# A change to a kernel

A Trainium2 kernel in Tile. Each change is traced through the code before it is run; then its result is given, and at the end why.

## The inputs

From the reference program:

~~~python
kernel_name = 'mk_recurrent_d1_jaxref_r4_6749d9'
~~~

The reference program's inputs, by name, type and shape:

~~~text
L0_attn_x: float32 [8, 512, 512]
L0_attn_Wq: float32 [512, 512]
L0_attn_bq: float32 [512]
L0_attn_Wk: float32 [512, 512]
L0_attn_bk: float32 [512]
L0_attn_Wv: float32 [512, 512]
L0_attn_bv: float32 [512]
L0_attn_Wo: float32 [512, 512]
L0_attn_bo: float32 [512]
L0_ffn_SU_ug: float32 [512]
L0_ffn_SU_dp: float32 [2048]
L0_ffn_Wscale_ug: float32 [4096]
L0_ffn_Wscale_dp: float32 [512]
L0_ffn_W_up: float32 [2048, 512]
L0_ffn_W_gate: float32 [2048, 512]
L0_ffn_W_down: float32 [512, 2048]
~~~

## The kernel

This version passes the check below. Parts that the changes do not touch are left out, as marked.

~~~python
from contextlib import ExitStack, contextmanager
import concourse.bass as bass
import concourse.tile as tile
from concourse import mybir
from concourse.masks import make_identity
from concourse._compat import with_exitstack
F32 = mybir.dt.float32
AF = mybir.ActivationFunctionType
ALU = mybir.AluOpType
PSUM = bass.MemoryType.PSUM
DRAM = bass.MemoryType.DRAM
P1, P2, P7, P3, P4, P5, P6 = range(7)
@with_exitstack
def kernel_body(
# ... lines 15 to 17 left out
    wq_t: bass.AP,
    wk_t: bass.AP,
    wv_t: bass.AP,
    wo_t: bass.AP,
    wup_t: bass.AP,
    wgate_t: bass.AP,
    wdown_t: bass.AP,
    cols: bass.AP,
    bo: bass.AP,
    wscale_dp: bass.AP,
    out: bass.AP,
):
    nc = tc.nc
    P = 128
    B, L, D = x.shape
    FF = wup_t.shape[1]
    KD = D // P
    NT = L // P
    NF = FF // P
    NG = NF // 2
    NU = NG // 2
    H = L // 2
    EPS = 1e-5
    QSCALE = 32 ** -0.5
    const = ctx.enter_context(tc.tile_pool(name="const", bufs=1))
    xop = ctx.enter_context(tc.tile_pool(name="xop", bufs=1))
    hop = ctx.enter_context(tc.tile_pool(name="hop", bufs=2))
    wpool = ctx.enter_context(tc.tile_pool(name="wpool", bufs=4))
    xin = ctx.enter_context(tc.tile_pool(name="xin", bufs=1))
    t8 = ctx.enter_context(tc.tile_pool(name="t8", bufs=6))
    snap = ctx.enter_context(tc.tile_pool(name="snap", bufs=6))
    small = ctx.enter_context(tc.tile_pool(name="small", bufs=2))
    ps = ctx.enter_context(tc.tile_pool(name="ps", bufs=2, space=PSUM))
    dram = ctx.enter_context(tc.tile_pool(name="dram", bufs=1, space=DRAM))
    @contextmanager
    def background(behind=150):
        at = tc.cur_priority
        tc.cur_priority = at + behind
        yield
        tc.cur_priority = at
    cols_sb = const.tile([P, cols.shape[1]], F32, tag="cols", name="cols_sb")
    offs = {}
    at = 0
    for name, n in (
        ("bq", KD), ("bk", KD), ("bv", KD), ("su_ug", KD),
        ("su_dp", NF), ("w_up", NF), ("w_gate", NF),
    ):
        offs[name] = at
# ... lines 66 to 73 stand in the diff
    su_ug = const.tile([P, KD], F32, tag="su_ug", name="su_ug")
    su_dp = const.tile([P, NF], F32, tag="su_dp", name="su_dp")
    def load_x(b, t=None, parts=1):
        if t is None:
            t = xin.tile([P, 3, 7, P], F32, tag="x", name=f"x_{b}")
            t = t.rearrange("p c s e -> p (c s e)")[:, : NT * D].rearrange("p (n d) -> p n d", n=NT)
        n = NT // parts
        for i in range(0, NT, n):
            nc.sync.dma_start(
                t[:, i : i + n], x[b, i * P : (i + n) * P, :].rearrange("(n p) d -> p n d", p=P)
            )
        return t
    def layernorm(b, xt, parts=1):
        n = NT // parts
        for i in range(0, NT, n):
            mv = small.tile([P, n, 2], F32, tag="mv", name=f"mv_{b}_{i}")
            for t in range(n):
                st = small.tile([P, 6], F32, tag="st", name=f"st_{b}_{i}_{t}")
                nc.vector.bn_stats(st, xt[:, i + t, :])
                nc.vector.bn_aggr(mv[:, t, :], st)
            rstd = small.tile([P, n], F32, tag="rstd", name=f"rstd_{b}_{i}")
            nc.vector.tensor_scalar(rstd, mv[:, :, 1], EPS, None, ALU.add)
            nc.scalar.activation(rstd, rstd, AF.Sqrt)
            nc.vector.reciprocal(rstd, rstd)
            for t in range(n):
                nc.vector.tensor_scalar(
                    xt[:, i + t, :], xt[:, i + t, :], mv[:, t, 0:1], rstd[:, t : t + 1],
                    ALU.subtract, ALU.mult,
                )
    def transposed(b, xt, xo):
        s = b % 2
        for t in range(NT):
            pt = ps.tile([P, KD, P], F32, tag="t", name=f"pt_{b}_{t}")
            for c in range(KD):
                nc.tensor.transpose(pt[:, c, :], xt[:, t, c * P : (c + 1) * P], ident)
            q = 2 * (t // 2)
            o = xo[:, :, q : q + 2, t % 2 * P : t % 2 * P + P]
            if s == 0:
                nc.scalar.copy(o[:, P1 : P2 + 1], pt.rearrange("p (h j) t -> p h j t", h=2))
            else:
                b12, b22 = pt[:, 0:2], pt[:, 2:4]
                nc.scalar.copy(o[:, P3], b22)
                nc.vector.tensor_tensor(o[:, P5], b12, o[:, P1], ALU.subtract)
                nc.vector.tensor_tensor(o[:, P6], b22, o[:, P5], ALU.subtract)
                nc.vector.tensor_tensor(o[:, P7], o[:, P3], b12, ALU.subtract)
        if s == 1:
            o = xo[:, :, 0:4]
            nc.vector.tensor_tensor(o[:, P4], o[:, P2], o[:, P6], ALU.subtract)
    def inner_tokens(xo):
        nc.vector.tensor_tensor(xo[:, :, P5], xo[:, :, P7], xo[:, :, P1], ALU.subtract)
        nc.vector.tensor_tensor(xo[:, :, P6], xo[:, :, P3], xo[:, :, P5], ALU.subtract)
        nc.vector.tensor_tensor(xo[:, :, P4], xo[:, :, P2], xo[:, :, P6], ALU.subtract)
    def inner_t3(xo, factors):
        for i in factors:
            nc.vector.tensor_tensor(xo[:, i, P7], xo[:, i, P3], xo[:, i, P7], ALU.subtract)
    def encode_tokens(eng, o):
        eng.tensor_tensor(o[..., P5, :], o[..., P7, :], o[..., P1, :], ALU.subtract)
        eng.tensor_tensor(o[..., P6, :], o[..., P3, :], o[..., P5, :], ALU.subtract)
# ... lines 132 to 141 stand in the diff
        return wpool.tile([P, 2, 7, P], F32, tag="w", name=f"w_{name}")
    def keep_w(name, w):
        d = dram.tile([P, 2 * 7 * P], F32, tag=f"d_{name}", name=f"d_{name}")
        nc.sync.dma_start(d, w.rearrange("p j s e -> p (j s e)"))
# ... lines 146 to 157 stand in the diff
        for a in range(2):
            tiles = src[:, c0 + a * dc : c0 + a * dc + P].rearrange("(n p) e -> p n e", p=P)
            for b in range(2):
                n = n0 + b * dn
# ... lines 162 to 167 stand in the diff
        d = inner[u][:, :, ("gate", "up").index(m)]
        def store(c, t):
            nc.sync.dma_start(d[:, :, c, :], t)
        store(P1, w0[:, 0])
        store(P2, w0[:, 1])
        store(P4, w1[:, 1])
        t = xin.tile([P, 3, 7, P], F32, tag="x", name=f"s_{m}_{u}")
        nc.vector.tensor_tensor(t[:, 0], w1[:, 0], w1[:, 1], ALU.add)
        store(P5, t[:, 0])
        nc.vector.tensor_tensor(t[:, 1], t[:, 0], w0[:, 0], ALU.subtract)
        store(P6, t[:, 1])
        nc.vector.tensor_tensor(t[:, 2], w0[:, 1], t[:, 1], ALU.subtract)
        store(P3, t[:, 2])
        def s3():
            with background():
                nc.vector.tensor_tensor(t[:, 0], w0[:, 0], w1[:, 0], ALU.subtract)
                store(P7, t[:, 0])
        at(7, s3)
    agenda = []
    now = [0, 0]
    def at(place, fn):
        agenda.append((now[0] + place, now[1], fn))
        now[1] += 1
    def advance(n):
        now[0] += n
        while agenda and min(agenda)[0] < now[0]:
            step = min(agenda, key=lambda e: e[:2])
            agenda.remove(step)
            step[2]()
    def drain():
# ... lines 198 to 208 stand in the diff
                    start=(first and k == 0), stop=(k == n - 1), skip_group_check=True,
                )
        def snapshot(what, i):
# ... lines 212 to 274 stand in the diff
        sums = {}
        def product(p, i, first):
            for lane in range(2):
                nc.tensor.matmul(
                    p[:, lane], w[:, lane, i, :], x[:, i, :],
                    start=(first and lane == 0), stop=True, skip_group_check=True,
                )
        def read(what, m, q):
            s = snap.tile([P, 2, H], F32, tag="s", name=f"{what}_{name}")
            if add is None:
                nc.scalar.copy(s, px)
            else:
                nc.vector.tensor_tensor(s, px, add[:, m, :, q], ALU.add)
            return s
        def p1():
            product(px, P1, True)
            sums["a"] = read("sa", 0, 0)
        def p2():
            product(py, P2, True)
            nc.vector.tensor_tensor(out[:, 0, :, 0], sums["a"], py, ALU.add)
        def p7():
            product(pz, P7, True)
        def p6():
            product(px, P6, False)
            sums["b"] = read("sb", 1, 0)
        def p5():
            product(px, P5, False)
            sums["c"] = read("sc", 1, 1)
            nc.vector.tensor_tensor(out[:, 1, :, 1], sums["c"], pz, ALU.add)
        def p3():
            product(px, P3, False)
            if add is None:
                nc.scalar.copy(out[:, 0, :, 1], px)
            else:
                nc.vector.tensor_tensor(out[:, 0, :, 1], px, add[:, 0, :, 1], ALU.add)
        def p4():
            product(pz, P4, False)
            nc.vector.tensor_tensor(out[:, 1, :, 0], sums["b"], pz, ALU.add)
            if done:
                done()
        for place, fn in ((0, p1), (2, p2), (3, p7), (4, p6), (8, p5), (12, p3), (13, p4)):
            at(place, fn)
        advance(7)
    def x_rhs(xo):
        return lambda k, i: xo[:, i, k : k + 3 : 2, :]
    def attention(p, xo, get_w):
        co = hop.tile([P, 2, 7, L], F32, tag="h", name=f"co_{p}")
        def project(m, g, then):
            w = get_w(m, g)
            r = t8.tile([P, 2, 2, L], F32, tag="t", name=f"{m}_{p}_{g}")
            b = (col("b" + m, g), col("b" + m, g + 2))
            def whole(px):
                nc.scalar.activation(r[:, 0, 1], px, AF.Identity, bias=b[0])
                then(r)
            group(
                f"{m}_{p}_{g}", [w[:, 0], w[:, 1]], x_rhs(xo),
                (r[:, 0, 0], r[:, 1, 0], r[:, 1, 1]), whole, b,
            )
        def elu_plus_one(r, name):
            neg = t8.tile([P, 2, 2, L], F32, tag="t", name=f"neg_{name}")
            for h in range(2):
                nc.scalar.activation(neg[:, h], r[:, h], AF.Relu, scale=-1.0)
                nc.scalar.activation(neg[:, h], neg[:, h], AF.Exp, scale=-1.0)
                nc.vector.scalar_tensor_tensor(r[:, h], r[:, h], 1.0, neg[:, h], ALU.add, ALU.max)
        def heads(g):
            phi = {}
            def with_k(k):
                phi["k"] = k
                elu_plus_one(k, f"k_{p}_{g}")
            def with_v(v):
                k = phi["k"]
                for h in range(2):
                    nc.gpsimd.tensor_tensor(v[:, h], v[:, h], k[:, h], ALU.mult)
                    for s in range(2):
                        nc.vector.tensor_tensor_scan(
                            k[:, h, s], ones.to_broadcast([P, L]), v[:, h, s], 0.0, ALU.mult, ALU.add
                        )
            def with_q(q):
                k = phi["k"]
                elu_plus_one(q, f"q_{p}_{g}")
                for h in range(2):
                    nc.vector.scalar_tensor_tensor(
                        co[:, g, h : h + 3 : 2, :], k[:, h], QSCALE, q[:, h], ALU.mult, ALU.mult
                    )
                encode_tokens(nc.gpsimd, co[:, g])
            project("k", g, with_k)
            project("v", g, with_v)
            project("q", g, with_q)
        for g in range(2):
# ... lines 364 to 390 stand in the diff
        def with_gate(px):
            nc.scalar.activation(g[:, 0, 0], g[:, 0, 0], AF.Silu, scale=col("w_gate", f))
            nc.scalar.activation(g[:, 0, 1], px, AF.Silu, scale=col("w_gate", f))
            nc.scalar.activation(g[:, 1], g[:, 1], AF.Silu, scale=col("w_gate", f + NG))
        group(
            f"gate_{p}_{f}", [w[:, 0], w[:, 1]], x_rhs(xo),
            (g[:, 0, 0], g[:, 1, 0], g[:, 1, 1]), with_gate,
        )
        return g
    def up(p, f, g, xo, ho, get_w):
        w = get_w("up", f)
        r = t8.tile([P, 2, 2, L], F32, tag="t", name=f"u_{p}_{f}")
        def with_up(px):
            nc.gpsimd.tensor_tensor(ho[:, P1], g[:, 0, 0], r[:, 0, 0], ALU.mult)
            nc.vector.tensor_tensor(ho[:, P7], g[:, 0, 1], px, ALU.mult)
            nc.gpsimd.tensor_tensor(ho[:, P2 : P3 + 1 : 2], g[:, 1], r[:, 1], ALU.mult)
            encode_tokens(nc.gpsimd, ho)
        group(
            f"up_{p}_{f}", [w[:, 0], w[:, 1]], x_rhs(xo),
            (r[:, 0, 0], r[:, 1, 0], r[:, 1, 1]), with_up,
        )
    def hidden_unit(p, u, xo, ho, get_w, last):
        def new(name):
            return t8.tile([P, 2, 2, 2, H], F32, tag="t", name=f"{name}_{p}_{u}")
        def outer(i, out, add=None, done=None):
            w = get_w("gu", (u, i))
            block_product(f"gu_{p}_{u}_{i}", w, xo[:, i], out, add, done)
        def whole(t, lane):
            return t[:, :, lane].rearrange("p m q t -> p m (q t)")
        def sub(eng, c, a, b):
            eng.tensor_tensor(ho[:, :, c], ho[:, :, a], ho[:, :, b], ALU.subtract)
        def gated(t, a, s, eng):
            g = whole(t, 0)
            for m in range(2):
                nc.scalar.activation(g[:, m], g[:, m], AF.Silu, scale=col("w_gate", u + m * NU + a * NG))
            eng.tensor_tensor(ho[:, :, (P1, P7, P2, P3)[2 * a + s]], g, whole(t, 1), ALU.mult)
        eng = nc.vector if last else nc.gpsimd
        ra, rv, ru1 = new("a"), new("v"), new("u1")
        rest = {}
        def with_u1():
            rest["u3"] = r = new("u3")
            for m in range(2):
                nc.gpsimd.tensor_tensor(r[:, m], ru1[:, m], rv[:, m], ALU.add)
        def with_r():
            for m in range(2):
                nc.gpsimd.tensor_tensor(rv[:, m], rv[:, m], rr[:, m], ALU.add)
            gated(rv, 1, 1, nc.gpsimd)
        def with_c12():
            gated(rest["u3"], 0, 1, eng)
            sub(eng, P5, P7, P1)
            sub(eng, P6, P3, P5)
            sub(eng, P7, P3, P7)
        def with_c21():
            gated(ru1, 1, 0, eng)
            sub(eng, P4, P2, P6)
        outer(P1, ra)
        outer(P5, rv)
        outer(P6, ru1, ra, with_u1)
        outer(P2, ra, ra, lambda: gated(ra, 0, 0, nc.gpsimd))
        rr = new("r")
        outer(P7, rr, ru1, with_r)
        while "u3" not in rest:
# ... lines 453 to 501 stand in the diff
        eng.tensor_tensor(d[:, :, 0], s[:, :, 0], s[:, :, 1], ALU.add)
        eng.tensor_tensor(d[:, :, 1], s[:, :, 0], s[:, :, 1], ALU.subtract)
    def folded_w(name, src, f):
        w = raw_w(f"{name}_{f}", src, 0, 2, 1, f * P, NG * P)
        places = (slice(P1, P7 + 1, 2), slice(P2, P4 + 1, 3))
        rs = []
        def butterflies():
            t = t8.tile([P, 2, 2, 2, 2, P], F32, tag="t", name=f"r_{name}_{f}")
            r2, r = t[:, 0], t[:, 1]
            rs.append(r)
            a, b = (w[:, :, place, :] for place in places)
            nc.vector.tensor_tensor(r2[:, 0], a, b, ALU.add)
            nc.vector.tensor_tensor(r2[:, 1], a, b, ALU.subtract)
            nc.vector.tensor_tensor(r[:, :, 0], r2[:, :, 0], r2[:, :, 1], ALU.add)
            nc.vector.tensor_tensor(r[:, :, 1], r2[:, :, 0], r2[:, :, 1], ALU.subtract)
        def fold():
            for b in range(2):
                p = ps.tile([P, 2, 2, P], F32, tag="t", name=f"pw_{name}_{f}_{b}")
                tc.keep_in_program_order(
                    nc.tensor.matmul(
                        p.rearrange("p j a e -> p (j a e)"), had,
                        rs[0][:, b].rearrange("p j a e -> p (j a e)"), start=True, stop=True,
                    )
                )
                for j in range(2):
                    nc.scalar.activation(
                        w[:, j, places[b], :], p[:, j], AF.Copy, scale=su_ug[:, 2 * b + j : 2 * b + j + 1]
                    )
            encode_weights(nc.vector, w)
            folded[name, f] = w
            if f >= NU:
                with background():
                    inner_w(name, f - NU, folded[name, f - NU], w)
        return w, [(10, butterflies), (5, fold)]
    folded = {}
    wd_f = dram.tile([FF, D], F32, tag="wd_f", name="wd_f")
# ... lines 538 to 543 stand in the diff
        butterfly(nc.vector, r, r2, 1)
        return r
    def fold_down(o, r):
        for a in range(NF // 4):
            p = ps.tile([P, 4, P], F32, tag="t", name=f"pwd_{o}_{a}")
            tc.keep_in_program_order(
                nc.tensor.matmul(
                    p.rearrange("p c e -> p (c e)"), had,
                    r[:, 4 * a : 4 * a + 4].rearrange("p c e -> p (c e)"), start=True, stop=True,
                )
            )
            for c in range(4):
                nc.scalar.activation(
# ... lines 557 to 583 stand in the diff
        for u in range(NU):
            if p == 0:
                queue += [(p, m, f) for m in ("gate", "up") for f in (u, u + NU)]
# ... lines 587 to 602 stand in the diff
        key, w, steps = ahead.pop(0)
        assert key == (m, g), (key, m, g)
# ... lines 605 to 611 stand in the diff
                at(last[key] - now[0], step)
        return w
    xs = [
        load_x(b, hop.tile([P, 2, 7, D], F32, tag="h", name=f"x_{b}")[:, 0, :NT], parts=2)
# ... lines 616 to 625 stand in the diff
        s = src.rearrange("p (a t h) -> p a t h", t=2, h=1 << i)
        d = dst.rearrange("p (a t h) -> p a t h", t=2, h=1 << i)
        nc.gpsimd.tensor_tensor(d[:, :, 0, :], s[:, :, 0, :], s[:, :, 1, :], ALU.add)
        nc.gpsimd.tensor_tensor(d[:, :, 1, :], s[:, :, 0, :], s[:, :, 1, :], ALU.subtract)
        src = dst
    xo = xop.tile([P, 7, 7, H], F32, tag="xo", name="xo_0")
    for b in range(2):
        layernorm(b, xs[b], parts=2)
# ... lines 634 to 652 stand in the diff
                inner_tokens(xo)
        co = attention(p, xo, get_w)
        if p:
            inner_t3(xo, (P1, P5, P6, P2, P7))
            at(9, lambda: inner_t3(xo, (P3, P4)))
        more = p + 1 < B // 2
        hos = []
        def next_x():
            xs = [load_x(2 * p + 2), load_x(2 * p + 3)]
            for s in range(2):
                layernorm(2 * p + 2 + s, xs[s])
            return xs
# ... lines 665 to 673 stand in the diff
            else:
                ho = hop.tile([P, 2, 7, L], F32, tag="h", name=f"ho_{p}_{u}")
                hidden_unit(p, u, xo, ho, get_w, u % 2 == 1)
                if u == 0:
                    project_out(p, co, get_w)
            hos.append(ho)
# ... lines 680 to 699 stand in the diff
    import concourse.bacc as bacc
    from concourse.bass_utils import run_bass_kernel_spmd
    a = {k[3:]: np.asarray(v) for k, v in inputs.items()}
    def columns(v):
        return v.reshape(-1, 128).T
    laid = {
        "x": a["attn_x"],
        "wq_t": a["attn_Wq"].T,
        "wk_t": a["attn_Wk"].T,
        "wv_t": a["attn_Wv"].T,
        "wo_t": a["attn_Wo"].T,
        "wup_t": a["ffn_W_up"].T,
        "wgate_t": a["ffn_W_gate"].T,
        "wdown_t": a["ffn_W_down"].T,
        "cols": np.concatenate(
            [
                columns(a[n])
                for n in (
                    "attn_bq", "attn_bk", "attn_bv", "ffn_SU_ug", "ffn_SU_dp", "ffn_Wscale_ug",
                )
            ],
            axis=1,
        ),
        "bo": a["attn_bo"],
        "wscale_dp": a["ffn_Wscale_dp"],
    }
    nc = bacc.Bacc("TRN2", target_bir_lowering=False, num_devices=1)
    arrays, args = {}, []
    for name, v in laid.items():
        v = np.ascontiguousarray(v)
        arrays[f"in_{name}_dram"] = v
        args.append(
            nc.dram_tensor(f"in_{name}_dram", v.shape, mybir.dt.from_np(v.dtype), kind="ExternalInput").ap()
        )
    args.append(nc.dram_tensor("out_0_dram", _OUT, F32, kind="ExternalOutput").ap())
    with tile.TileContext(nc) as tc:
        kernel_body(tc, *args)
    r = run_bass_kernel_spmd(nc, [arrays], core_ids=[0])
    return r.results[0]["out_0_dram"]
~~~

## The check

Each version is built for the chip and then run in the instruction-level simulator with its race detector on. The run must end, and the outputs must be finite and agree with the reference within bounds. A version can fail by a data race, a semaphore race, a deadlock, NaN or inf, wrong values, a read of memory that it has not written, or a refusal by the build. The simulator fills memory that was never written with NaN and refuses most reads of bytes that still belong to an earlier tile. Tile gives a tile its slot at its first write; tiles of one tag take their slots in the order in which the code first writes them, while other ready work may be reordered; a deadlock over slots is found when the kernel is built.

## Change 1, to the kernel above

~~~diff
--- before.py
+++ after.py
@@ -66,8 +66,8 @@
         at += n
     def col(name, i, n=1):
         return cols_sb[:, offs[name] + i : offs[name] + i + n]
-    bo_c = const.tile([P, KD], F32, tag="bo_c", name="bo_c")
-    wsc_c = const.tile([P, KD], F32, tag="wsc_c", name="wsc_c")
+    bo_r = const.tile([P, D], F32, tag="bo_r", name="bo_r")
+    wsc_r = const.tile([P, P], F32, tag="wsc_r", name="wsc_r")
     ident = const.tile([P, P], F32, tag="ident", name="ident")
     had = const.tile([P, P], F32, tag="had", name="had")
     ones = const.tile([P, 1], F32, tag="ones", name="ones")
@@ -132,10 +132,11 @@
         eng.tensor_tensor(o[..., P4, :], o[..., P2, :], o[..., P6, :], ALU.subtract)
         eng.tensor_tensor(o[..., P7, :], o[..., P3, :], o[..., P7, :], ALU.subtract)
     def encode_weights(eng, w):
-        eng.tensor_tensor(w[:, :, P5, :], w[:, :, P7, :], w[:, :, P4, :], ALU.add)
-        eng.tensor_tensor(w[:, :, P6, :], w[:, :, P5, :], w[:, :, P1, :], ALU.subtract)
-        eng.tensor_tensor(w[:, :, P3, :], w[:, :, P2, :], w[:, :, P6, :], ALU.subtract)
-        eng.tensor_tensor(w[:, :, P7, :], w[:, :, P1, :], w[:, :, P7, :], ALU.subtract)
+        w = w.rearrange("p j s e -> p s j e") if len(w.shape) == 4 else w
+        eng.tensor_tensor(w[:, P5], w[:, P7], w[:, P4], ALU.add)
+        eng.tensor_tensor(w[:, P6], w[:, P5], w[:, P1], ALU.subtract)
+        eng.tensor_tensor(w[:, P3], w[:, P2], w[:, P6], ALU.subtract)
+        eng.tensor_tensor(w[:, P7], w[:, P1], w[:, P7], ALU.subtract)
     kept = {}
     inner = {}
     def new_w(name):
@@ -146,12 +147,18 @@
         kept[name] = d
         return w
     def stream_w(name):
-        w = new_w(name)
-        if isinstance(name, tuple):
-            u, i = name
+        w = new_w("%s_%s" % (name[0], name[1] if type(name[1]) is int else "%d_%d" % name[1]))
+        if name[0] == "gu":
+            u, i = name[1]
             nc.sync.dma_start(w, inner[u][:, i])
+        elif name[0] == "down":
+            h, i = name[1]
+            w = by_factor(w, 4)
+            nc.sync.dma_start(w, wd[h][:, i])
         else:
-            nc.sync.dma_start(w.rearrange("p j s e -> p (j s e)"), kept[name])
+            nc.sync.dma_start(flat(w), kept["%s_%d" % name])
+            if name[0] == "o":
+                w = by_factor(w)
         return w
     def raw_w(name, src, n0, dn, step, c0, dc):
         w = new_w(name)
@@ -162,6 +169,28 @@
                 place = (P1, P2, P7, P4)[2 * a + b]
                 nc.sync.dma_start(w[:, :, place, :], tiles[:, n : n + step + 1 : step])
         return w
+    def flat(w):
+        return w.rearrange("p j s e -> p (j s e)")
+    def by_factor(w, n=1):
+        w = flat(w) if len(w.shape) == 4 else w
+        w = w[:, : 7 * n * 2 * P] if n == 1 else w[:, : n * 2 * P]
+        return w.rearrange("p (s e) -> p s e", e=2 * P)
+    def rows_w(w, src, n0, dn):
+        for a in range(2):
+            for b in range(2):
+                n = n0 + b * dn
+                nc.sync.dma_start(
+                    w[:, (P1, P2, P7, P4)[2 * a + b]], src[n * P : (n + 1) * P, a * 2 * P : (a + 1) * 2 * P]
+                )
+    wd = [dram.tile([P, 7, 4, 2 * P], F32, tag=f"d_down_{h}", name=f"d_down_{h}") for h in range(2)]
+    def down_w(u, j):
+        t = t8.tile([P, 2, 7, P], F32, tag="t", name=f"wd_{u}_{j}")
+        w = by_factor(t)
+        rows_w(w, wd_f, u + NU * j, NG)
+        def encode():
+            encode_weights(nc.vector, w)
+            nc.sync.dma_start(wd[u // 2][:, :, 2 * (u % 2) + j], w)
+        at(8, encode)
     def inner_w(m, u, w0, w1):
         if u not in inner:
             inner[u] = dram.tile([P, 7, 2, 7, P], F32, tag=f"d_gu_{u}", name=f"d_gu_{u}")
@@ -198,11 +227,11 @@
         advance(max([0] + [e[0] + 1 - now[0] for e in agenda]))
     def bank(tag, name, n):
         return ps.tile([P, n, L // n], F32, tag=tag, bufs={"px": 3, "py": 1, "pz": 2}[tag], name=f"{tag}_{name}")
-    def group(name, ws, rhs, dst, then, bias=(None, None), early=None, at_x=None, add=False, done=None):
+    def group(name, ws, rhs, dst, then, bias=(None, None)):
         n = len(ws)
         u = n
-        def product(p, i, first, ks=None):
-            for k in ks or range(n):
+        def product(p, i, first):
+            for k in range(n):
                 r = rhs(k, i)
                 nc.tensor.matmul(
                     p.rearrange("p a t -> p (a t)") if len(r.shape) == 2 else p, ws[k][:, i, :], r,
@@ -212,63 +241,117 @@
             s = snap.tile([P, L], F32, tag="s", name=f"{what}_{name}")
             b = bias[min(i, 1)]
             p = px.rearrange("p a t -> p (a t)")
-            if add:
-                nc.vector.tensor_tensor(s, p, dst[i], ALU.add)
-            elif b is None:
+            if b is None:
                 nc.scalar.copy(s, p)
             else:
                 nc.scalar.activation(s, p, AF.Identity, bias=b)
             return s
         def output(i, s, p):
             nc.vector.tensor_tensor(dst[i], s, p.rearrange("p a t -> p (a t)"), ALU.add)
-            if done:
-                done(i)
         px, py, pz = (bank(t, name, 2) for t in ("px", "py", "pz"))
         sums = {}
-        def p1(ks=None):
-            product(px, P1, True, ks)
-            if ks is None or n - 1 in ks:
-                sums["a"] = snapshot("sa", 0)
+        def p1():
+            product(px, P1, True)
+            sums["a"] = snapshot("sa", 0)
         def p2():
             product(py, P2, True)
             output(0, sums["a"], py)
         def p6():
             product(px, P6, False)
             sums["b"] = snapshot("sb", 1)
-        def p7(ks=None):
-            product(pz, P7, True, ks)
+        def p7():
+            product(pz, P7, True)
         def p5():
             product(px, P5, False)
             sums["c"] = snapshot("sc", 2)
             output(2, sums["c"], pz)
         def p3():
             product(px, P3, False)
-            if at_x:
-                at_x(px.rearrange("p a t -> p (a t)"))
         def p4():
             product(pz, P4, False)
             output(1, sums["b"], pz)
-            if then:
-                then(px.rearrange("p a t -> p (a t)"))
-        if early:
-            a, b = range(early), range(early, n)
-            at(0, lambda: p1(a))
-            at(u, lambda: p7(a))
-            late = max([u] + [e[0] - now[0] for e in agenda])
-            at(late, lambda: p1(b))
-            at(late, lambda: p7(b))
-            at(late, p6)
-            at(late + u, p2)
-            at(late + 2 * u, p5)
-        else:
-            at(0, p1)
-            at(u, p2)
-            at(3 * u, p6)
-            at(5 * u, p7)
-            at(6 * u, p5)
+            then(px.rearrange("p a t -> p (a t)"))
+        at(0, p1)
+        at(u, p2)
+        at(3 * u, p6)
+        at(5 * u, p7)
+        at(6 * u, p5)
         at(9 * u, p3)
         at(11 * u, p4)
         advance(7 * u)
+        between()
+    def token_groups(name, n, tok, wts, dst, add=None, early=None, done=None):
+        px, py, pz = {}, {}, {}
+        sums, ws = {}, {}
+        def product(p, i, g, first, ks=None):
+            if i not in ws:
+                ws[i] = wts(i)
+            for k in ks or range(n):
+                t = tok(k, i)
+                for c in range(2):
+                    nc.tensor.matmul(
+                        p[:, c], t[:, (2 * g + c) * P : (2 * g + c + 1) * P], ws[i](k),
+                        start=(first and k == 0 and c == 0), stop=(k == n - 1), skip_group_check=True,
+                    )
+        def read(what, o, a, s, g):
+            if o is None:
+                o = snap.tile([P, 2, 2 * P], F32, tag="s", name=f"{what}_{name}_{g}")
+            if add is None:
+                nc.scalar.copy(o, px[g])
+            else:
+                nc.vector.tensor_tensor(o, px[g], add(a, s, g), ALU.add)
+            return o
+        def output(o, p, a, s, g):
+            nc.vector.tensor_tensor(dst(a, s, g), o, p, ALU.add)
+            if done:
+                done(a, s, g)
+        def p1(g, ks=None):
+            if g not in px:
+                px[g] = bank("px", f"{name}_{g}", 2)
+            product(px[g], P1, g, True, ks)
+            if ks is None or n - 1 in ks:
+                sums["a", g] = read("sa", None, 0, 0, g)
+        def p7(g, ks=None):
+            if g not in pz:
+                pz[g] = bank("pz", f"{name}_{g}", 2)
+            product(pz[g], P7, g, True, ks)
+        def p2(g):
+            py[g] = bank("py", f"{name}_{g}", 2)
+            product(py[g], P2, g, True)
+            output(sums["a", g], py[g], 0, 0, g)
+        def p6(g):
+            product(px[g], P6, g, False)
+            sums["b", g] = read("sb", None, 1, 0, g)
+        def p5(g):
+            product(px[g], P5, g, False)
+            s = read("sc", None, 1, 1, g)
+            output(s, pz[g], 1, 1, g)
+        def p3(g):
+            product(px[g], P3, g, False)
+            read("", dst(0, 1, g), 0, 1, g)
+            if done:
+                done(0, 1, g)
+        def p4(g):
+            product(pz[g], P4, g, False)
+            output(sums["b", g], pz[g], 1, 0, g)
+        steps = [(p, g) for p in (p1, p7) for g in range(2)]
+        place = 0
+        if early:
+            a, b = range(early), range(early, n)
+            for p, g in steps:
+                at(place, lambda p=p, g=g: p(g, a))
+                place += early
+            place = max([place] + [e[0] - now[0] for e in agenda])
+            for p, g in steps:
+                at(place, lambda p=p, g=g: p(g, b))
+                place += n - early
+            steps = []
+        steps += [(p2, 0), (p6, 0), (p2, 1), (p6, 1)]
+        steps += [(p, g) for p in (p5, p3, p4) for g in range(2)]
+        for p, g in steps:
+            at(place, lambda p=p, g=g: p(g))
+            place += n
+        advance(place)
         between()
     def block_product(name, w, x, out, add, done):
         px, py, pz = (bank(t, name, 2) for t in ("px", "py", "pz"))
@@ -364,27 +447,26 @@
             heads(g)
         return co
     def put_by(name, t):
-        d = dram.tile([P, 4 * L], F32, tag=f"d_{name}", name=f"d_{name}")
-        nc.sync.dma_start(d, t.rearrange("p o s t -> p (o s t)"))
+        d = dram.tile([P, NT * D], F32, tag=f"d_{name}", name=f"d_{name}")
+        nc.sync.dma_start(d, t.rearrange("p n d -> p (n d)"))
         kept[name] = d
     def fetch(name):
-        t = t8.tile([P, 2, 2, L], F32, tag="t", name=name)
-        nc.sync.dma_start(t.rearrange("p o s t -> p (o s t)"), kept[name])
+        t = t8.tile([P, NT, D], F32, tag="t", name=name)
+        nc.sync.dma_start(t.rearrange("p n d -> p (n d)"), kept[name])
         return t
+    def block(t, a, g):
+        return t[:, 2 * g : 2 * g + 2, a * 2 * P : (a + 1) * 2 * P]
     def project_out(p, co, get_w):
-        def out_tiles(g):
-            w = get_w("o", g)
-            b = (bo_c[:, g : g + 1], bo_c[:, g + 2 : g + 3])
-            r = t8.tile([P, 2, 2, L], F32, tag="t", name=f"o_{p}_{g}")
-            def whole(px):
-                nc.scalar.activation(r[:, 0, 1], px, AF.Identity, bias=b[0])
-                put_by(f"s_{p}_{g}", r)
-            group(
-                f"o_{p}_{g}", [w[:, 0], w[:, 1]], lambda k, i: co[:, k, i, :],
-                (r[:, 0, 0], r[:, 1, 0], r[:, 1, 1]), whole, b,
-            )
-        for g in range(2):
-            out_tiles(g)
+        ws = [get_w("o", k) for k in range(2)]
+        r = [t8.tile([P, NT, D], F32, tag="t", name=f"o_{p}_{s}") for s in range(2)]
+        def bias(a, s, g):
+            return bo_r[:, a * 2 * P : (a + 1) * 2 * P].unsqueeze(1).to_broadcast([P, 2, 2 * P])
+        token_groups(
+            f"o_{p}", 2, lambda k, i: co[:, k, i, :], lambda i: lambda k: ws[k][:, i],
+            lambda a, s, g: block(r[s], a, g), bias,
+        )
+        for s in range(2):
+            put_by(f"s_{p}_{s}", r[s])
     def gate(p, f, xo, get_w):
         w = get_w("gate", f)
         g = t8.tile([P, 2, 2, L], F32, tag="t", name=f"g_{p}_{f}")
@@ -453,49 +535,38 @@
             advance(1)
         outer(P3, rest["u3"], rest["u3"], with_c12)
         outer(P4, ru1, rr, with_c21)
-    def down(p, half, hos, get_w, ds, ss):
-        def out_tiles(g):
-            ws = [get_w("down", (g, 2 * half + k)) for k in range(2)]
-            wl = [ws[k // 2][:, k % 2] for k in range(4)]
-            places = ((0, 0), (1, 0), (1, 1))
-            eng = (nc.gpsimd, nc.vector)[g]
-            if half:
-                d, r = ds[g], ss[g]
-            else:
-                d = t8.tile([P, 2, 2, L], F32, tag="t", name=f"dn_{p}_{g}")
-            def gated(o, s):
-                nc.scalar.activation(
-                    d[:, o, s], d[:, o, s], AF.Silu, scale=wsc_c[:, g + 2 * o : g + 2 * o + 1]
+    def down(p, half, hos, get_w, ds=None, ss=None, ys=None):
+        if half == 0:
+            ds = [t8.tile([P, NT, D], F32, tag="t", name=f"dn_{p}_{s}") for s in range(2)]
+        parts = {}
+        def gated(a, s, g):
+            d, r, y = (block(t[s], a, g) for t in (ds, ss, ys))
+            nc.scalar.activation(d, d, AF.Silu)
+            last = p == B // 2 - 1 and (a, s) == (1, 0)
+            (nc.vector if last else nc.gpsimd).tensor_tensor(r, r, d, ALU.mult)
+            nc.vector.tensor_tensor(y, y, r, ALU.add)
+            parts[s, g] = parts.get((s, g), 0) + 1
+            if parts[s, g] == 2:
+                nc.sync.dma_start(
+                    out[2 * p + s, 2 * g * P : (2 * g + 2) * P].rearrange("(n p) d -> p n d", p=P),
+                    ys[s][:, 2 * g : 2 * g + 2],
                 )
-                eng.tensor_tensor(r[:, o, s], r[:, o, s], d[:, o, s], ALU.mult)
-            def at_x(px):
-                if half == 0:
-                    nc.scalar.copy(d[:, 0, 1], px)
-                else:
-                    nc.vector.tensor_tensor(d[:, 0, 1], d[:, 0, 1], px, ALU.add)
-                    gated(0, 1)
-            group(
-                f"dn_{p}_{half}_{g}", wl, lambda k, i: hos[k // 2][:, k % 2, i, :],
-                [d[:, o, s] for o, s in places],
-                None if half else (lambda px: put_by(f"d_{p}_{g}", d)),
-                early=(None if g else 3 if p == 0 else 2), at_x=at_x, add=(half == 1),
-                done=(lambda i: gated(*places[i])) if half else None,
-            )
-        for g in range(2):
-            out_tiles(g)
+        def wts(i):
+            w = get_w("down", (half, i))
+            return lambda k: w[:, k]
+        def at_ds(a, s, g):
+            return block(ds[s], a, g)
+        token_groups(
+            f"dn_{p}_{half}", 4, lambda k, i: hos[k // 2][:, k % 2, i, :], wts, at_ds,
+            at_ds if half else None, 3 if p == 0 else 2, gated if half else None,
+        )
+        if half == 0:
+            for s in range(2):
+                put_by(f"d_{p}_{s}", ds[s])
     def load_y(p, s):
         y = t8.tile([P, NT, D], F32, tag="t", name=f"y_{p}_{s}")
         nc.sync.dma_start(y, x[2 * p + s].rearrange("(n p) d -> p n d", p=P))
         return y
-    def finish(p, ss, ys):
-        for s in (1, 0):
-            for t in range(NT):
-                y = ys[s][:, t]
-                pt = ps.tile([P, KD, P], F32, tag="t", name=f"po_{p}_{s}_{t}")
-                for o in range(KD):
-                    nc.tensor.transpose(pt[:, o, :], ss[o % 2][:, o // 2, s, t * P : (t + 1) * P], ident)
-                nc.vector.tensor_tensor(y, y, pt.rearrange("p o t -> p (o t)"), ALU.add)
-                nc.sync.dma_start(out[2 * p + s, t * P : (t + 1) * P, :], y)
     def butterfly(eng, dst, src, h):
         s = src.rearrange("p (a t h) e -> p a t (h e)", t=2, h=h)
         d = dst.rearrange("p (a t h) e -> p a t (h e)", t=2, h=h)
@@ -538,6 +609,8 @@
     def butterflies_down(o, rs):
         r, r2 = rs[:, o % 2], rs[:, 2]
         nc.sync.dma_start(r, wdown_t[:, o * P : (o + 1) * P].rearrange("(c p) e -> p c e", p=P))
+        nc.sync.dma_start(wsc_r, wscale_dp[o * P : (o + 1) * P].partition_broadcast(P))
+        nc.vector.tensor_tensor(r, r, wsc_r.unsqueeze(1).to_broadcast([P, NF, P]), ALU.mult)
         butterfly(nc.vector, r2, r, 8)
         butterfly(nc.vector, r, r2, 4)
         butterfly(nc.vector, r2, r, 2)
@@ -557,27 +630,25 @@
                     r[:, 4 * a + c], p[:, c], AF.Copy, scale=su_dp[:, 4 * a + c : 4 * a + c + 1]
                 )
         nc.sync.dma_start(wd_f[:, o * P : (o + 1) * P].rearrange("(c p) e -> p c e", p=P), r)
-    sources = {"q": wq_t, "k": wk_t, "v": wv_t, "o": wo_t}
+    sources = {"q": wq_t, "k": wk_t, "v": wv_t}
     def first_w(m, g):
         if m == "gate":
             return folded_w(m, wgate_t, g)
         if m == "up":
             return folded_w(m, wup_t, g)
-        if m == "down":
-            og, u = g
-            name, eng = f"down_{og}_{u}", nc.vector
-            w = raw_w(name, wd_f, u, NG, NU, og * P, 2 * P)
+        name, eng = f"{m}_{g}", nc.gpsimd
+        if m == "o":
+            t = new_w(name)
+            w = by_factor(t)
+            rows_w(w, wo_t, g, 2)
         else:
-            name, eng = f"{m}_{g}", nc.gpsimd
-            w = raw_w(name, sources[m], 0, 2, 1, g * P, 2 * P)
+            t = w = raw_w(name, sources[m], 0, 2, 1, g * P, 2 * P)
         def encode():
             encode_weights(eng, w)
-            keep_w(name, w)
+            keep_w(name, t)
         return w, [(5, encode)]
     def later_w(m, g):
-        if m == "gu":
-            return stream_w(g), []
-        return stream_w(f"down_{g[0]}_{g[1]}" if m == "down" else f"{m}_{g}"), []
+        return stream_w((m, g)), []
     queue = []
     for p in range(B // 2):
         queue += [(p, m, g) for g in range(2) for m in ("k", "v", "q")]
@@ -587,16 +658,16 @@
             else:
                 queue += [(p, "gu", (u, i)) for i in (P1, P5, P6, P2, P7, P3, P4)]
             if u == 0:
-                at_o = len(queue) - (3 if p == 0 else 0)
+                at_o = len(queue) - (2 if p == 0 else 0)
                 queue[at_o:at_o] = [(p, "o", 0), (p, "o", 1)]
             if u % 2:
-                queue += [(p, "down", (g, u - 1 + k)) for g in range(2) for k in range(2)]
+                queue += [(p, "down", (u // 2, i)) for i in (P1, P7, P2, P6, P5, P3, P4)]
     ahead = []
     last = {}
     def ask(n):
         while queue and len(ahead) < n:
             p, m, g = queue.pop(0)
-            w, steps = (first_w if p == 0 else later_w)(m, g)
+            w, steps = (first_w if p == 0 and m != "down" else later_w)(m, g)
             ahead.append(((m, g), w, steps))
     def get_w(m, g):
         ask(3)
@@ -605,7 +676,7 @@
         while steps:
             steps.pop(0)[1]()
         for i, (key, _, steps) in enumerate(ahead):
-            left = 1 + (i > 0 and key[0] != "down")
+            left = 1 + (i > 0 and key[0] != "o")
             while steps and len(steps) >= left:
                 place, step = steps.pop(0)
                 last[key] = max(now[0] + place, last.get(key, 0) + 4)
@@ -616,10 +687,9 @@
         for b in range(2)
     ]
     nc.scalar.dma_start(cols_sb, cols)
-    nc.scalar.dma_start(bo_c, bo.rearrange("(c p) -> p c", p=P))
-    nc.scalar.dma_start(wsc_c, wscale_dp.rearrange("(c p) -> p c", p=P))
+    nc.scalar.dma_start(bo_r, bo.partition_broadcast(P))
     make_identity(nc, ident)
-    had2 = const.tile([P, P], F32, tag="had2", name="had2")
+    had2 = t8.tile([P, P], F32, tag="t", name="had2")
     src = ident
     for i in range(7):
         dst = had if i % 2 == 0 else had2
@@ -634,19 +704,23 @@
         transposed(b, xs[b], xo)
     nc.vector.memset(ones, 1.0)
     nc.vector.tensor_scalar(su_ug, col("su_ug", 0, KD), D ** -0.5, None, ALU.mult)
-    nc.vector.tensor_tensor(su_dp, col("su_dp", 0, NF), col("w_up", 0, NF), ALU.mult)
-    nc.vector.tensor_scalar(wsc_c, wsc_c, FF ** -0.5, None, ALU.mult)
+    nc.vector.scalar_tensor_tensor(
+        su_dp, col("su_dp", 0, NF), FF ** -0.5, col("w_up", 0, NF), ALU.mult, ALU.mult
+    )
     rs = hop.tile([P, 3, NF, P], F32, tag="h", name="rd")
     rd = {}
     groups = [0]
+    plan = {}
+    for o, (a, b) in enumerate(((0, 2), (4, 6), (6, 8), (8, 10))):
+        plan.setdefault(a, []).append(lambda o=o: rd.update({o: butterflies_down(o, rs)}))
+        plan.setdefault(b, []).insert(0, lambda o=o: fold_down(o, rd[o]))
+    for n, u, j in ((10, 0, 0), (10, 0, 1), (11, 1, 0), (11, 1, 1), (16, 2, 0), (17, 2, 1), (18, 3, 0), (19, 3, 1)):
+        plan.setdefault(n, []).append(lambda u=u, j=j: down_w(u, j))
     def between():
-        n = groups[0]
+        for step in plan.pop(groups[0], []):
+            with background():
+                step()
         groups[0] += 1
-        if n % 3 == 2 and n // 3 < 4:
-            fold_down(n // 3, rd[n // 3])
-        if n % 3 == 0 and n // 3 < 4:
-            with background():
-                rd[n // 3] = butterflies_down(n // 3, rs)
     for p in range(B // 2):
         if p:
             with background():
@@ -665,9 +739,9 @@
         for u in range(NU):
             if p == 0:
                 gs = [gate(p, u, xo, get_w)]
+                gs.append(gate(p, u + NU, xo, get_w))
                 if u == 0:
                     project_out(p, co, get_w)
-                gs.append(gate(p, u + NU, xo, get_w))
                 ho = hop.tile([P, 2, 7, L], F32, tag="h", name=f"ho_{p}_{u}")
                 for m in range(2):
                     up(p, u + m * NU, gs[m], xo, ho[:, m], get_w)
@@ -680,20 +754,19 @@
             if more and u == (2 if p else 3):
                 xs = next_x()
             if u == 1:
-                down(p, 0, hos, get_w, None, None)
+                down(p, 0, hos, get_w)
                 hos = []
         if more:
             xo = xop.tile([P, 7, 7, H], F32, tag="xo", name=f"xo_{p + 1}")
             for s in range(2):
                 transposed(2 * p + 2 + s, xs[s], xo)
         ds, ss = [], []
-        for g in range(2):
-            ds.append(fetch(f"d_{p}_{g}"))
-            ss.append(fetch(f"s_{p}_{g}"))
-        ys = {s: load_y(p, s) for s in (1, 0)}
-        down(p, 1, hos, get_w, ds, ss)
+        for s in range(2):
+            ds.append(fetch(f"d_{p}_{s}"))
+            ss.append(fetch(f"s_{p}_{s}"))
+        ys = [load_y(p, s) for s in range(2)]
+        down(p, 1, hos, get_w, ds, ss, ys)
         drain()
-        finish(p, ss, ys)
 _OUT = (8, 512, 512)
 def kernel(**inputs):
     import numpy as np
~~~

### Trace

1. The hunks in order:
- Constants: `bo_c`/`wsc_c` become `bo_r` [128,512] and `wsc_r` [128,128].
- `encode_weights` indexes the factor axis first, taking 3-D or 4-D weights.
- `stream_w` has a "down" arm reading `wd[h][:, i]`, and "o" is seen `by_factor`.
- New: `flat`, `by_factor`, `rows_w`, DRAM tiles `wd`, and `down_w` (tag "t" of t8).
- `group` loses early/add/done; new `token_groups` uses px (3 banks), py (1), pz (2) and snap.
- `put_by`, `fetch`, `project_out` and `down` hold tokens on partitions; `finish` goes.
- `butterflies_down` multiplies by `wsc_r`; `su_dp` takes FF^-0.5.
- Queue order, `get_w` look-ahead, `had2` into t8, `plan` by group number, and the tail fetches change.

2. Space. NF = 16, NG = 8, NU = 4. Bytes per partition: t8 6×8192 = 49152; hop 2×28672 = 57344; wpool 4×7168 = 28672; xop 50176; xin 10752; snap 6×2048 = 12288. That is 208384. Const: cols 256, bo_r 2048, wsc_r, ident and had 512 each, ones 32, su_ug 32, su_dp 64, together 3968. small is 2×96 = 192. The total is 212544 against about 212,800 (the Trainium skill's SBUF page gives about 208 KiB usable). About 300 bytes remain. PSUM: 3+1+2+2 = 8 banks.

3. Algebra of `token_groups`. The old product is W_i^T X_i; the new one takes tokens as stationary, giving its transpose. Old outputs: P2 to (0,0), P5 to (1,1), P3 to (0,1), P4 to (1,0). New `output`/`read` calls name the same (a,s). Biases: `sa` a=0, `sb` and `sc` a=1, P3 a=0, as before. For "o", the old input block was j+2b; `rows_w(w, wo_t, g, 2)` gives g+2b with g as k. For down, the old row was u+8b+4j; `rows_w(w, wd_f, u + NU * j, NG)` is equal, stored at 2*(u%2)+j, matching `hos[k // 2][:, k % 2]`. The values agree.

4. Shapes. `by_factor(w)` is [128,7,256]; `by_factor(w, 4)` is [128,4,256], equal to `wd[h][:, i]`. The matmul takes [128,128] by [128,256] into `p[:, c]`, half a bank. `block` is [128,2,256], as are px and the broadcast bias.

5. Accumulation bits. `start=(first and k == 0 and c == 0)` clears the bank once. Does c=1 then overwrite? By the Trainium skill's PSUM page a matmul without the first flag overwrites where the bit is clear, so yes. In the early form at p=0, k = 0..2 run first, then k = 3 without start, which adds. `ks or range(n)` sees a non-empty range.

6. Is o1 used before its encode? `project_out` calls `get_w("o", k)` twice with no advance, and P7 is used at place 4, while an encode scheduled then would land at 5. But at get_w of gate 4, ahead is [o0, o1], and `left = 1 + (i > 0 and key[0] != "o")` is 1 for o1, so its encode lands at +5 inside that group's advance of 14. Closed.

7. Key order. The p=0 queue is gate 0, gate 4, o0, o1, up 0, up 4; `at_o = len(queue) - 2` matches the moved call. Down's queue P1, P7, P2, P6, P5, P3, P4 equals the first uses in `steps`. All down places lie below the final `place`, so no key is left over. The assert holds.

8. Is `wd` written before it is read? p=0 group numbers: attention 0..5, gates 6, 7, o 8, ups 9, 10, gates 11, 12, ups 13, 14, down 15. Folds run at 2, 6, 8, 10; `insert(0, ...)` puts fold 3 ahead of `down_w` at 10, so all of `wd_f` is stored. Encodes come 8 places after 10 and 11, inside groups 11 and 12. The first load of (0,P1) is asked at get_w(up 1), the start of group 13. Half 1: `down_w` at 16..19, stores done within group 20, first load at group 22. Closed.

9. Scale. `wsc_r` multiplies columns; butterflies act on c and `had` on rows, so it commutes. FF^-0.5 sits once in `su_dp`, and `Silu` loses its scale. `rs` halves: bf2 at 6 rewrites half 0 after fold 0 at 2; bf3 rewrites half 1 after fold 1 at 6.

10. PSUM slots. Down early, p=0: places 0, 3, 6, 9; the preceding up's p4 is at 8, before the third pz at 9. Later passes: 0, 2, 4, 6, with the block's p4 at 6 and a lower sequence number. `project_out` at p=0: pz of g=1 is first written at 6 while gate 4's p4 is at 8. Does this lock? That p4 needs its own pz and px, weights, `xo`, `g` and `sums["b"]`, none of which needs the new tile. It can be issued while the slot is awaited. The in-order fold matmuls fall outside places 6..8: up 0's fold is at 14. No cycle.

11. Weight slots. P1, P7, P2, P6 are live when P7 is taken: four. Later P2, P6, P5, P3: four. At get_w(o1) the load of up 4 waits for gate 4's last matmul, which does not need up 4.

12. t8 slots. During `project_out`: two gates, r of up 0, r of up 4, and two o tiles make 6. Group 11: g 4, u 4, two wd tiles, r of gate 5 and the new gate make 6. Tail: ds, ss, ys make 6; leftover `rr` and `ru1` only delay ys. hop: `ho_0_0` takes the slot of `co`, released after group 8; `ho_0_1` takes that of `rs`, last used at 10.

13. Tail. In `gated`, (s,g) counts a=0 and a=1, then stores rows 2gP..(2g+2)P. `sa`, `sb`, `sc` each read ds before their block is overwritten, so the sum enters once. The gpsimd operands are SBUF; each vector op has at most one PSUM input. Removing `finish` leaves no output block unstored: s 0..1, g 0..1 cover 512 rows each.

14. Weighing. The riskiest accesses are the `wd` load traced ahead of its stores, closed by the `plan` numbers in step 8, and the third pz in step 10, closed by independence of the older p4. The space margin is thin but positive. No fault is certain on any schedule, so the forecast is a pass.

Verdict before the run: it passes the check (chance of passing: 80 in 100).

### Result

The version read memory that it had not written, or went out of bounds.

~~~text
RuntimeError: Attempt to read data for sbuf tensor w_gate_2_1423 (id: 153) accessed memory that's potentially conflicting with
  - w_down_0_6_1318 (line 143, id: 143)
~~~

## Trying a fix

The read through `w_gate_2` meets bytes last written by `w_down_0_6`, the P6 weights of half 0, so gate 2 lacks a factor that only `encode_weights` writes. `down` now calls `get_w` inside agenda steps, but `advance(place)` adds the whole length to `now[0]` before running any. Hence `get_w` for P3 and P4 puts gate 2's butterflies and fold at 10 and 14 past the group's end and empties its step list. `group` then runs gate 2's P6 product at place 6, before both. The change's single `advance(place)`, with the lazy `wts`, sets this off. A repair can let `now[0]` follow the steps. Doing so in `token_groups` covers both of its callers and leaves other groups' timing and the four weight slots alone.

~~~diff
--- before.py
+++ after.py
@@ -352,5 +352,6 @@
             at(place, lambda p=p, g=g: p(g))
             place += n
-        advance(place)
+        for _ in range(place):
+            advance(1)
         between()
     def block_product(name, w, x, out, add, done):
~~~

In half 0 of the first pass P3 starts at 40 and P4 at 48, and the group ends at 56. Gate 2's butterflies now land at 51 and its fold at 55, before gate 2 starts; gate 6's fold lands at 63. No tile or byte is added. The butterflies take a t8 slot during the down product, beside two sums, which leaves room. A later fault that this one hid remains the main risk. Chance of passing: 82 in 100.

The patched version passed the check.

The pass confirms that gate 2's fold is traced before its first product once `now[0]` follows the steps of `token_groups`. The patch cures the fault, and the code shows no part of the change given up. The margin is one place, 55 against 56. `get_w` still does not run a step that is popped but pending, so it could be mended as well. The patched version was not run on a chip.

## Why change 1 failed

The deciding rule, from the code and the message, is that a write must be traced before the read that needs it. Before the change every `get_w` call stood outside `advance`, with `now[0]` at the current place, so each place that `get_w` scheduled was counted from there.

A chip would be harmed: by the code's order, P1 and P2 multiply unfolded weights and P6 leftover bytes (not run).

The trace in hindsight. Step 7 checked only the order of keys: "no key is left over. The assert holds." It never asked what `now[0]` is when `wts` calls `get_w` inside `advance`, nor followed the encoding steps of gate 2, the first key after down.

Step 6 asked the right question for o1, but `project_out` calls `get_w` outside `advance`, so its closure does not carry over to down. In the passing kernel `out_tiles`, `gate`, `up`, `project` and `outer` all call it outside.

Step 8 did this tracing for the down weights only. Step 14 ranked `wd` and the third pz as riskiest and missed the moved `get_w`. Its sentence "No fault is certain on any schedule" is false: gate 2's p6 is traced before its `fold` whatever order the scheduler picks.

To carry over. When a change moves a call that schedules work into a callback of the scheduler, check what the clock reads during the callback. Then place each scheduled write of the next consumer's tile against that consumer's first reads.
